# A change to a kernel

A Trainium2 kernel in raw Bass. Each change is traced through the code before it is run; then its result is given, and at the end why.

## The inputs

From the reference program:

~~~python
kernel_name = 'mk_gps_d1_gnn_r8_c18a45'
~~~

The reference program's inputs, by name, type and shape:

~~~text
x: float32 [6250, 256]
src: int32 [100000]
dst: int32 [100000]
L0_gnn_W1l: float32 [256, 256]
L0_gnn_b1: float32 [256]
L0_gnn_W1r: float32 [256, 256]
L0_gnn_W2l: float32 [256, 256]
L0_gnn_b2: float32 [256]
L0_gnn_W2r: float32 [256, 256]
L0_mix_Wqkv: float32 [768, 256]
L0_mix_ln1_g: float32 [256]
L0_mix_ln1_b: float32 [256]
L0_mix_W1: float32 [256, 256]
L0_mix_b1: float32 [256]
L0_mix_W2: float32 [256, 256]
L0_mix_b2: float32 [256]
L0_mix_ln2_g: float32 [256]
L0_mix_ln2_b: float32 [256]
L0_ffn_W1: float32 [256, 1024]
L0_ffn_b1: float32 [1024]
L0_ffn_Wg: float32 [1024, 8]
L0_ffn_bg: float32 [8]
L0_ffn_Wd: float32 [8, 1024, 256]
L0_ffn_bd: float32 [8, 256]
~~~

## The kernel

This version passes the check below. Parts that the changes do not touch are left out, as marked.

~~~python
from contextlib import ExitStack
import concourse.bass as bass
import concourse.mybir as mybir
F32, F16, BF16, I32 = mybir.dt.float32, mybir.dt.float16, mybir.dt.bfloat16, mybir.dt.int32
ALU, ACT, AX = mybir.AluOpType, mybir.ActivationFunctionType, mybir.AxisListType
P = 128
N, C, EDGES = 6250, 256, 100000
CH = C // P
TILES = -(-N // P)
LAST_ROWS = N - (TILES - 1) * P
SC = 4
SUPER = EDGES // (SC * P) + 2
PAD_NODE = TILES * P - 1
CHUNKS = -(-EDGES // P)
ITEMS = SUPER + TILES - 1
RING, RING2 = 8, 16
RINGS = RING, RING2
PACK = 4
HEADS, HD = 8, 32
HID, NE = 1024, 8
HJ = HID // P
SLOTS = (N + NE * (P - 1)) // P
EPS_LN, EPS_ATTN = 1e-5, 1e-6
ITEMS_A, ITEMS_B, ITEMS_2 = 3, 2, 5
NS = ITEMS_2
NO_ROW = 1 << 20
SPLIT_AT = 3
RB_SLOTS = 8
OB_SLOTS = 4
HROW = HID + C
assert SLOTS % RB_SLOTS == 0 and RB_SLOTS % OB_SLOTS == 0
OPENED = 16
assert ITEMS == TILES * (ITEMS_A + ITEMS_B) == TILES * ITEMS_2
GROUP = 7
assert TILES % GROUP == 0
HALVES = [(0, 4), (4, GROUP)]
# ... lines 37 to 42 stand in the diff
WALKS = ((0, ITEMS_A), (ITEMS_A * TILES, ITEMS_B), (0, ITEMS_2))
def rows(t):
    return slice((TILES - 1 - t) * P, (TILES - t) * P)
class Chain:
    def __init__(self, sem, names):
        self.sem, self.names, self.at = sem, list(names), 0
    def done(self, ins, name):
        assert self.names[self.at] == name
        self.at += 1
        ins.then_inc(self.sem, 1)
    def wait(self, eng, name):
        eng.wait_ge(self.sem, self.names.index(name) + 1)
class Turn:
    def __init__(self, eng, base, offsets, less=0, regs=None):
        self.base, self.less = base, less
        self.regs = regs or {o: eng.snap(eng.to_reg(base + o)) if o else base for o in offsets}
    def __add__(self, n):
        return Turn(None, self.base, (), self.less - n, self.regs)
    def __sub__(self, n):
        return self + -n
    def plus(self, n):
        n -= self.less
        return self.regs[n] if n in self.regs else self.base + n
def raw(i):
    return i.base - i.less if isinstance(i, Turn) and i.less else i.base if isinstance(i, Turn) else i
class Line:
    def __init__(self, sem, name, events, lead=0, shared={}):
        self.names, self.at, self.n = list(events), 0, len(events)
        assert len(set(self.names)) == self.n
        self.lead = {e: lead.get(e, 0) if isinstance(lead, dict) else lead for e in self.names}
        self.given = {e: n for e, n in self.lead.items() if n}
        self.sems = {}
        for e in self.names:
            self.sems[e], self.lead[e] = shared[e] if e in shared else (sem(f"{name}_{e}"), self.lead[e])
    def done(self, ins, name):
        assert self.names[self.at % self.n] == name, (self.names[self.at % self.n], name)
        self.at += 1
        ins.then_inc(self.sems[name], 1)
    def skip(self, eng, name):
        assert self.names[self.at % self.n] == name
        self.at += 1
        eng.sem_inc(self.sems[name], 1)
    def wait(self, eng, name, i, back=0):
# ... lines 86 to 97 left out
    def wait(self, eng, name, i, back=0):
# ... lines 99 to 107 left out
def build(nc, x, srcL, dstL, dst_tail, w, out):
    with ExitStack() as ctx:
# ... lines 110 to 115 left out
        xh_d = dram("xh_d", [TILES * P, 2 * C], F16)
        hh_d = dram("hh_d", [TILES * P, 2 * C], F16)
# ... lines 118 to 122 left out
        big = sb("big", [P, XN + RING * SC * C])
        ringf, late = big[:, XN:], big[:, XN + (RING - PACK) * SC * C:]
        G = ringf.bitcast(F16).rearrange("p (r j c) -> p r j c", r=RING, j=SC)
        G2 = big[:, 0:RING2 * SC * C].bitcast(F16).rearrange("p (r j c) -> p r j c", r=RING2, j=SC)
        GS = G, G2
        assert XN + (RING - PACK) * SC * C >= max(WD, RING2 * SC * C) and NE * C <= PACK * SC * C
        S = sb("S", [P, NS, SC, P], F16)
        edges = sb("edges", [P, 2, SUPER * SC])
# ... lines 131 to 136 left out
        ones16 = sb("ones16", [P, P], F16)
        zero16 = sb("zero16", [1, 2 * C], F16)
# ... lines 139 to 148 left out
        HL = sb("HL", [P, 2 * C], F16)
# ... lines 150 to 202 left out
        inflow = big[:, XN + 3 * SC * C:]
        assert (2 * GROUP + XBS) * C <= (RING - 3) * SC * C and max((1 + n) % RING for n in range(2)) < 3
        xhl = inflow.bitcast(F16).rearrange("p (a c) -> p a c", c=2 * C)[:, 0:2 * GROUP, :].rearrange("p (g s) c -> p g s c", g=2)
        xb = inflow[:, 2 * GROUP * C:(2 * GROUP + XBS) * C].rearrange("p (t c) -> p t c", c=C)
        def halves(i):
            g, u = divmod(i, GROUP)
            row = xhl[:, g % 2, GROUP - 1 - u, :]
            return row[:, 0:C], row[:, C:2 * C]
        st6 = sb("st6", [P, TILES, 6])
        mv = sb("mv", [P, TILES, 2])
        LG = sb("LG", [P, TILES, NE])
        ii, ik, it = sb("ii", [P, P + 3], I32), sb("ik", [P, 2 * P], I32), sb("it", [P, TILES], I32)
        iof, ikf, itf = sb("iof", [P, P + 3]), sb("ikf", [P, 2 * P]), sb("itf", [P, TILES])
        upper = sb("upper", [P, P], F16)
        scrap = sb("scrap", [1, 32], I32)
        ab = abuf.rearrange("p a c -> p (a c)")
        tl, klast, cmp = ab[:, 0:SUPER].bitcast(I32), ab[:, 256:256 + SUPER], ab[:, 512:512 + SUPER]
        tlf, tf = ab[:, 768:768 + SUPER], ab[:, 1024:1024 + 2 * P]
        fw, lastf = ab[0:1, 512 + SUPER:512 + SUPER + TILES], ab[0:1, 1280:1280 + 2 * P]
        ckc = sb("ckc", [P, 2])
        sd, rstd, shift = sb("sd", [P, TILES]), sb("rstd", [P, TILES]), sb("shift", [P, TILES])
        mx, nv, posi = sb("mx", [P, TILES]), sb("nv", [P, TILES]), sb("posi", [P, TILES], I32)
        TE = TILES * NE
        flat = edges.rearrange("p a b -> p (a b)")
        E1, E2 = (flat[:, n * TE:(n + 1) * TE].rearrange("p (t e) -> p t e", e=NE) for n in range(2))
        run = flat[:, 2 * TE:3 * TE + 1]
        upto, below = (run[:, n:n + TE].rearrange("p (e t) -> p e t", t=TILES) for n in (1, 0))
        rank = flat[:, 3 * TE + 2:4 * TE + 2].rearrange("p (e t) -> p e t", t=TILES)
        E16 = sb("E16", [P, NE, TILES], F16)
        w8, stp, ctf = sb("w8", [P, NE]), sb("stp", [P, NE]), sb("ctf", [P, NE])
        cti, start = sb("cti", [P, NE], I32), sb("start", [P, NE + 1])
        ete = sb("ete", [1, SLOTS, NE - 1])[:]
        etf, et = sb("etf", [1, SLOTS]), sb("et", [1, SLOTS], I32)
        prob = sb("prob", [P, TILES])
        OLS = [a[:, 0:GROUP * P].rearrange("p (t r) -> p t r", r=P)
               for a in (Gf, S.rearrange("p a b c -> p (a b c)").bitcast(F32))]
        RHS = [Gf[:, GROUP * (P + n * 3 * SLOTS):GROUP * (P + (n + 1) * 3 * SLOTS)].rearrange("p (t k s) -> p t k s", k=3, s=SLOTS)
               for n in range(2)]
        node_g, node_s = sb("node_g", [P, SLOTS], I32), sb("node_s", [P, SLOTS], I32)
        prob_s, place = sb("prob_s", [P, SLOTS]), sb("place", [P, SLOTS])
        RB = res.rearrange("p a c -> p (a c)")[:, 0:RB_SLOTS * HROW].rearrange("p (t c) -> p t c", c=HROW)
        o_sb = Gf[:, 0:OB_SLOTS * C].rearrange("p (t c) -> p t c", c=C)
        pb = [ctx.enter_context(nc.psum_tensor(f"bank{i}", [P, 512], F32)) for i in range(8)]
        AGG, CNT, FT, FO, B4, B5, B6, B7 = pb
        FH = FT[:, C:2 * C]
        FR = B7
        FU, FV = B5[:, C:2 * C], FT[:, C:2 * C]
        numbers_p, m_p = FO[:, 0:P], FO[:, C:2 * C]
# ... lines 251 to 256 stand in the diff
        d_w, d_w2, d_wd = d_x[:3]
        X_IN = 16 * GROUP
        d_g = [sem(f"d_g{r}") for r in range(RING2)]
        d_edges, d_bias, d_ck, s_gb2, d_fbd = (sem(n) for n in ("d_edges", "d_bias", "d_ck", "s_gb2", "d_fbd"))
        d_xst = [sem(f"d_xst{n}") for n in range(2)]
        d_x0 = sem("d_x0")
        d_h, d_q, d_lx, d_lq, d_store2 = (sem(n) for n in ("d_h", "d_q", "d_lx", "d_lq", "d_store2"))
# ... lines 264 to 269 stand in the diff
        passed = sem("passed")
        def hold(e):
            e.sem_inc(passed, 1)
        p_const, v_st = sem("p_const"), sem("v_st")
        v_var, a_sd, v_scale = sem("v_var"), sem("a_sd"), sem("v_scale")
        a_xn, a_hi, p_low, pe_norm, v_xnT = (sem(n) for n in ("a_xn", "a_hi", "p_low", "pe_norm", "v_xnT"))
        VI = Line(sem, "v_item", ["S"])
        PI = Line(sem, "pe_item", ["sum"], NS)
        s_sum = PI.sems["sum"]
        VM1 = Line(sem, "v_mean1", ["cnt", "rc", "lo", "mean"])
        AM1 = Line(sem, "a_meanT1", ["mT"], 1)
        VB1 = Line(sem, "v_hidden1", ["hi", "hlo"], 2)
        AH1 = Line(sem, "a_hiddenT1", ["hT"], 2)
        VR1 = Line(sem, "v_res1", ["res"], 4)
        AX1 = Line(sem, "a_xT1", ["xT"], 1)
        AR1 = Line(sem, "a_relu1", ["relu"], 2)
        PT1 = Line(sem, "pe_tr1", ["tr1"], 1)
        PH1 = Line(sem, "pe_h1", ["h"], 1)
        PB1 = Line(sem, "pe_hidden1", ["tr2", "r2"], {"tr2": 2, "r2": 3})
        VM2 = Line(sem, "v_mean2", ["lo", "mean"])
        AM2 = Line(sem, "a_meanT2", ["mT"], 1)
        VL2 = Line(sem, "v_lg2", ["lg"], 4)
        PT2 = Line(sem, "pe_tr2", ["tr1"])
        PO2 = Line(sem, "pe_o2", ["o"], 1)
        PX2 = Line(sem, "pe_x2", ["tr"])
        PG2 = Line(sem, "pe_hid2", ["h0", "h1"])
        PQ2 = Line(sem, "pe_hidT2", ["t0", "t1"])
        PL2 = Line(sem, "pe_lg2", ["lg"], 3)
        AT2 = Line(sem, "a_x2T", ["xT"], 2)
        AG2 = Line(sem, "a_hid2", ["g0", "g1"], 3)
        AH2 = Line(sem, "a_hidT2", ["e0", "e1"], 3)
        AXA = Line(sem, "a_xTA", ["xT"])
        AMA = Line(sem, "a_mixa", ["ek", "rk", "v", "eq", "rq"], {"v": 1})
        VMA = Line(sem, "v_mixa", ["one", "k", "q"], {"k": 1})
        PMA = Line(sem, "pe_mixa", ["kv", "q"])
        PAC = Line(sem, "pe_acc", ["acc"], 1)
        v_kv = Chain(sem("v_kv"), [f"s{i}" for i in range(20)])
        PMt = Line(sem, "pe_att", ["t"])
        PMB = Line(sem, "pe_mlp", ["tr", "w1", "w2"], {"tr": 1, "w1": 1, "w2": 2})
        AS2 = Line(sem, "a_s2", ["s2"], 2)
        AMB = Line(sem, "a_mlp", ["x1T0", "x1T1", "gl0", "gl1"], 1)
        VD = Line(sem, "v_ln", ["st2", "ag2", "den", "rc", "tz", "s", "st1", "ag1"] + chain_names("")
                  + ["n1", "n2", "res"])
        VX2 = Line(sem, "v_x2", ["x2"] + ln_names("G") + ["xf"], {"x2": 1, "xf": 2},
                   {"G" + n: (VD.sems[m], TILES + 2) for n, m in zip(ln_names(""), ["st1", "ag1"] + chain_names(""))})
        v_rt = Chain(sem("v_rt"), [f"s{i}" for i in range(200)])
        pe_rt, a_rt, s_et = sem("pe_rt"), sem("a_rt"), sem("s_et")
        VP = Loop(sem("v_perm"), [x + h for h in "01" for x in ("tile", "row")])
        GP = Loop(sem("p_perm"), [x + h for h in "01" for x in ("node", "prob")])
        PP = Loop(sem("pe_perm"), ["sum0", "sum1"])
        s_perm, s_fbd = sem("s_perm"), sem("s_fbd")
        assert RING2 - RING == RB_SLOTS
        d_rb = d_g[RING:]
        RB_BASE = [16 * sum(len(chunks(c)) for c in range(SUPER) if ring(1, c) == RING + u) for u in range(RB_SLOTS)]
        d_out = [sem(f"d_out{u}") for u in range(OB_SLOTS)]
        VT = Line(sem, "v_tailT", ["e1"], 2)
        VO = Line(sem, "v_out", ["o"], 2)
        AT = Line(sem, "a_tailT", ["e0"], 2)
        PT = Loop(sem("pe_tailT"), ["t0", "t1"])
        PY = Line(sem, "pe_y", ["y"], 2)
        def rstds(eng, line, i, p, n=1):
            var, v, y, c, d = (lnt[:, 1:2 * n:2], *(lnt[:, 2 * k:2 * k + n] for k in (2, 3, 4, 5)))
            k2 = 0.375 ** 0.5
            def step(ins, name):
                line.done(ins, p + name)
                line.wait(eng, p + name, i)
            step(eng.tensor_scalar(v, var, EPS_LN, None, ALU.add), "v")
            step(eng.tensor_scalar(y.bitcast(I32), v.bitcast(I32), -0.5, float(0x5F1FFFF9), ALU.mult, ALU.add), "y0")
            step(eng.scalar_tensor_tensor(c, y, -0.703952009, v, ALU.mult, ALU.mult), "a1")
            step(eng.tensor_tensor(d, c, y, ALU.mult), "b1")
            step(eng.scalar_tensor_tensor(y, d, 1.68191391, y, ALU.add, ALU.mult), "y1")
            step(eng.scalar_tensor_tensor(c, y, k2, v, ALU.mult, ALU.mult), "a2")
            step(eng.tensor_tensor(d, c, y, ALU.mult), "b2")
            step(eng.scalar_tensor_tensor(c, d, -1.25 / k2, d, ALU.add, ALU.mult), "c2")
            step(eng.scalar_tensor_tensor(y, c, 1.875, y, ALU.add, ALU.mult), "y2")
        def layer_norm(eng, line, i, p, x_in):
            line.done(eng.bn_stats(lnt[:, 16:22], x_in), p + "st")
            line.wait(eng, p + "st", i)
            hold(eng)
            line.done(eng.bn_aggr(lnt[:, 0:2], lnt[:, 16:22]), p + "ag")
            line.wait(eng, p + "ag", i)
            rstds(eng, line, i, p)
        def within(e, v, hi):
            return nc.s_assert_within(e.snap(v), 0, hi, skip_runtime_bounds_check_because="from the table of items, which "
                                      "counts at most SUPER superchunks and TILES tiles")
        class Walk:
            def __init__(self, e, body, n, nu, first):
                self.e, self.nu, self.u = e, nu, 0
                self.w = e.value_load(words[0:1, n, bass.ds(body, 1)])
                self.k = body * nu + first
                self.t, self.last = self.kept(self.w & 63, TILES - 1), None
                self.c = self.chunk()
            def kept(self, v, hi):
                e = self.e
                return nc.s_assert_within(e.snap(e.to_reg(v)), 0, hi, skip_runtime_bounds_check_because="from the table of "
                                          "items, which counts at most SUPER superchunks and TILES tiles")
            def chunk(self):
                return self.kept((self.t + (SUPER - 1 - self.u) - self.k) & 255, SUPER - 1)
# ... lines 368 to 371 left out
                self.last = self.kept((self.w >> (6 + self.u)) & 1, 1)
                self.u += 1
                self.t = self.kept(t + self.last, TILES - 1)
                if self.u < self.nu and self.c is not None:
                    self.c = self.chunk()
                return t, self.last
        class Ends(Walk):
            def chunk(self):
                return None
        class Chunks(Walk):
            def __init__(self, e, body, n, nu, first, layer):
                self.e, self.nu, self.ready, self.items, self.u = e, nu, 1 + layer * SUPER, 1 + layer * ITEMS, 0
                self.w = e.value_load(words[0:1, 3 + n, bass.ds(body, 1)])
                self.k = body * nu + first
                self.set_counts((self.w & 255) + self.ready)
            def set_counts(self, c):
                self.c, self.s = self.e.snap(self.e.to_reg(c)), self.e.snap(self.e.to_reg(self.k + (self.u + self.items)))
            def ends(self):
                k, c, self.u = self.k + self.u, self.c, self.u + 1
                stays = self.kept((self.w >> (7 + self.u)) & 1, 1)
                if self.u < self.nu:
                    self.set_counts(c + stays)
                return lambda: within(self.e, (k + self.ready - c) & 63, TILES - 1), stays
        def part(e, t, back, do):
            if isinstance(t, int):
                if 0 <= t - back < TILES:
                    do(t - back)
            elif back == 0:
                do(t)
            else:
                with e.If(t.base > back - 1):
                    do(t - back)
        def tile(e, t):
            if isinstance(t, int) or not t.less:
                return raw(t)
            return within(e, raw(t) & 63, TILES - 1 - t.less)
        def matmuls(eng, out_ap, pairs):
            for n, (a, b) in enumerate(pairs):
                ins = eng.matmul(out_ap, a, b, start=(n == 0), stop=(n == len(pairs) - 1))
            return ins
        def landed(layer, c):
            return 16 * sum(len(chunks(n)) for m in range(layer + 1) for n in range(SUPER)
                            if ring(m, n) == ring(layer, c) and (m < layer or n <= c))
        block = ctx.enter_context(nc.Block())
        @block.sync
        def _(e):
            for n, s in enumerate([d_h, d_q, d_sth]):
                e.dma_start(scrap[:, n:n + 1], dst_tail[0:1].unsqueeze(0)).then_inc(s, 3 * OPENED if s is d_h else OPENED)
            def load(g):
                for t in (*range(g * GROUP + 1, (g + 1) * GROUP), g * GROUP):
                    if t > 0:
                        e.dma_start(res[:, t, :], x[rows(t), :]).then_inc(d_x0 if 0 < t <= FIRST else d_x[g], 16)
                    else:
                        e.wait_ge(p_setup, 3)
                        e.dma_start(res[0:LAST_ROWS, t, :], x[(TILES - 1) * P:N, :]).then_inc(d_x[g], 16)
            for g in range(X_FIRST):
                load(g)
            e.wait_ge(s_ck, 1)
            e.dma_start(ck_d.rearrange("(p j) -> p j", j=2), ckc[:, 0:2]).then_inc(d_ck, 16)
            def half(a):
                return a.rearrange("(h p) o -> p h o", p=P)
            loads = [(wq, half(w["wqkvT"])[:, :, 0:C]), (wkv, half(w["wqkvT"])[:, :, C:3 * C]),
                     (w1r, half(w["w1rT"])), (w1l, half(w["w1lT"])), (w2r, half(w["w2rT"])),
                     (mw1, half(w["mw1T"])), (mw2, half(w["mw2T"])),
                     (lnT[:, 0:CH], w["ln1_gL"]), (lnT[:, CH:2 * CH], w["ln1_bL"]),
                     (lng2, w["ln2_g"].partition_broadcast(P)), (mb1, w["mb1L"])]
            loads2 = [(w2l, half(w["w2lT"])), (fw1, half(w["fw1"])), (fwg, w["fwg"].rearrange("(j p) e -> p j e", p=P))]
            for g in range(TILES // GROUP):
                for a, b in STORED if g + 1 < TILES // GROUP else LAST_STORED:
                    e.wait_ge(p_low, g * GROUP + b)
                    e.dma_start(xh_d[rows(g * GROUP + b - 1).start:rows(g * GROUP + a).stop, :].rearrange("(s p) c -> p s c", p=P),
                                xhl[:, g % 2, GROUP - b:GROUP - a, :]).then_inc(d_xst[g % 2], 16)
                if g == 0:
                    e.wait_ge(d_ck, 16)
                    e.dma_start(tv[:], ck_d.partition_broadcast(P)).then_inc(d_ck, 16)
                    e.wait_ge(v_dst, 1)
                    e.dma_start(srcx, srcL).then_inc(d_src, 16)
                if g + X_FIRST < TILES // GROUP:
                    load(g + X_FIRST)
                else:
                    for a, b in loads[3 * (g + X_FIRST - GROUP):3 * (g + X_FIRST - GROUP) + 3]:
                        e.dma_start(a[:] if not isinstance(a, bass.AP) else a, b).then_inc(d_w, 16)
            def relay(layer, c):
# ... lines 455 to 468 stand in the diff
                e.dma_start(wd[:, k:k + 1, :, :].rearrange("p a j c -> p (a j) c"),
                            w["fwd"][k:k + 1].rearrange("a (j p) c -> p (a j) c", p=P)).then_inc(d_wd, 16)
            for u in range(OB_SLOTS):
                e.wait_ge(d_out[u], 16 * (SLOTS // OB_SLOTS))
        @block.gpsimd
        def _(e):
            e.memset(res[:, 0, :], 0.0).then_inc(p_setup, 1)
            for c in range(2):
                rest = G[:, ring(0, c), len(chunks(c)):, :]
                e.memset(rest.bitcast(F32), 0.0).then_inc(p_setup, 1)
            e.iota(ii[:, 0:P], pattern=[[1, P]], base=0, channel_multiplier=0).then_inc(p_const, 1)
            e.iota(ii[:, P:P + 2], pattern=[[-1, 2]], base=ITEMS - 1, channel_multiplier=-2).then_inc(p_const, 1)
            e.iota(ii[:, P + 2:P + 3], pattern=[[1, 1]], base=0, channel_multiplier=1).then_inc(p_const, 1)
            e.iota(ik[:], pattern=[[1, 2 * P]], base=0, channel_multiplier=0).then_inc(p_const, 1)
            e.iota(it[:], pattern=[[-P, TILES]], base=(TILES - 1) * P, channel_multiplier=1).then_inc(p_const, 1)
            rest = bias_f[:, 3 * C:]
            def rest_step(n):
                k, part = divmod(n, 3)
                if n == 7:
                    e.tensor_copy(fbg, rest[:, HID:]).then_inc(p_setup, 1)
                elif n == 6:
                    e.tensor_copy(fb1, rest[:, 0:HID].rearrange("q (p j) -> q j p", j=HJ)).then_inc(p_setup, 1)
                elif part == 0:
                    e.tensor_copy(bias_t[:], rest).then_inc(p_setup, 1)
                elif part == 1:
                    e.tensor_tensor(bias_t[:], bias_t[:], minus[:, k:k + 1].to_broadcast([3, HID + NE]), ALU.mult).then_inc(p_setup, 1)
                else:
                    e.tensor_tensor(rest, rest, bias_t[:], ALU.add).then_inc(p_setup, 1)
                e.wait_ge(p_setup, n + 4)
            e.wait_ge(s_const, 1)
            e.wait_ge(d_bias, 16 * 6)
            for n in range(3):
                rest_step(n)
            for i in range(TILES):
                g, u = divmod(i, GROUP)
                e.wait_ge(a_hi, i + 1)
                hi, low = halves(i)
                e.tensor_tensor(low, xb[:, i % XBS, :], hi, ALU.subtract).then_inc(p_low, 1)
                if u == 1 and g < 5:
                    rest_step(g + 3)
            e.sem_inc(s_gb2, 1)
            for layer in range(2):
                table = (xh_d, hh_d)[layer]
                if layer == 0:
                    e.wait_ge(d_xst[1], 16 * len(STORED) * 3)
                    e.wait_ge(d_xst[0], 16 * (len(STORED) * 3 + len(LAST_STORED)))
                    e.wait_ge(pe_norm, TILES)
                else:
                    AX1.wait(e, "xT", TILES - 1)
                    for c in range(2):
                        e.memset(G2[:, ring(1, c), len(chunks(c)):, :].bitcast(F32), 0.0).then_inc(p_setup, 1)
                    e.wait_ge(d_h, 3 * OPENED + 16 * TILES)
                e.wait_ge(d_src, 16)
                for c in range(SUPER):
                    r = ring(layer, c)
                    if c == RING and layer == 0:
                        e.wait_ge(s_free, 1)
                    if c >= RINGS[layer]:
                        n, left = divmod(c - RINGS[layer], PACK)
                        if left == 0:
                            of = TILES - 1 - n
                            word = e.value_load(free_words[0:1, of:of + 1], min_val=0, max_val=(1 << 24) - 1)
# ... lines 531 to 537 stand in the diff
            e.wait_ge(d_sth, OPENED + 16 * TILES)
            for g in range(TILES // GROUP):
                RH = RHS[g % 2]
                for h, (a, b) in enumerate(HALVES):
                    VP.wait(e, f"tile{h}", g)
                    for k, (name, by) in enumerate((("node", itf), ("prob", prob))):
                        GP.done(e.tensor_tensor(RH[:, a:b, k, :], RH[:, a:b, 2, :], by[:, g * GROUP + a:g * GROUP + b].unsqueeze(2)
                                                .to_broadcast([P, b - a, SLOTS]), ALU.mult), f"{name}{h}")
            e.wait_ge(s_perm, 1)
            def gather_h(i):
                u = i % RB_SLOTS
                e.indirect_dma_start(RB[:, u, :], None, hx_d, bass.IndirectOffsetOnAxis(ap=node_g[:, i:i + 1], axis=0)
                                     ).then_inc(d_rb[u], 16)
            def scatter(i):
                u = i % OB_SLOTS
                e.indirect_dma_start(out, bass.IndirectOffsetOnAxis(ap=node_s[:, i:i + 1], axis=0),
                                     o_sb[:, u, :], None, bounds_check=N - 1, oob_is_err=False).then_inc(d_out[u], 16)
            for i in range(RB_SLOTS):
                gather_h(i)
            for i in range(SLOTS):
                VO.wait(e, "o", i)
                scatter(i)
                if i + RB_SLOTS < SLOTS:
                    gather_h(i + RB_SLOTS)
        @block.vector
        def _(e):
            n_setup = [0]
            def step(ins):
                v_setup.done(ins, f"s{n_setup[0]}")
                v_setup.wait(e, f"s{n_setup[0]}")
                n_setup[0] += 1
            for l in (PI, AM1, VB1, AH1, VR1, AX1, AR1, PT1, PH1, PB1, AM2, VX2, VL2, PO2, PL2, AT2, AG2, AH2, AMA, VMA, PAC,
                      PMB, AS2, AMB, VO, VT, AT, PY):
                for n, lead in l.given.items():
                    e.sem_inc(l.sems[n], lead)
            e.wait_ge(p_const, 5)
            step(e.tensor_copy(iof[:, 0:P + 3], ii[:]))
            step(e.tensor_scalar(ident[:], iof[:, 0:P], iof[:, P + 2:P + 3], None, ALU.is_equal))
            step(e.tensor_scalar(upper[:], iof[:, 0:P], iof[:, P + 2:P + 3], None, ALU.is_gt))
# ... lines 577 to 583 left out
            e.sem_inc(s_const, 1)
            step(e.tensor_copy(ikf[:], ik[:]))
            step(e.tensor_copy(itf[:], it[:]))
            step(e.tensor_scalar(vmask[:], itf[:], float(N), None, ALU.is_lt))
            def stats(g):
                for i in range(g * GROUP, (g + 1) * GROUP):
# ... lines 590 to 596 left out
                    e.bn_stats(st6[:, t, :], res[:, t, :]).then_inc(v_st, 1)
                e.wait_ge(v_st, (g + 1) * GROUP)
                for i in range(g * GROUP, (g + 1) * GROUP):
                    e.bn_aggr(mv[:, i, :], st6[:, i, :]).then_inc(v_var, 1)
                e.wait_ge(v_var, (g + 1) * GROUP)
            def scales(g):
                of = slice(g * GROUP, (g + 1) * GROUP)
                e.wait_ge(a_sd, g + 2)
                step(e.reciprocal(rstd[:, of], sd[:, of]))
                e.scalar_tensor_tensor(shift[:, of], mv[:, of, 0], -1.0, rstd[:, of], ALU.mult, ALU.mult).then_inc(v_scale, 1)
            def item_counts():
                e.wait_ge(d_edges, 32)
                step(e.tensor_scalar(tl, tv.bitcast(I32)[:, 0:SUPER], 7, None, ALU.logical_shift_right))
                step(e.tensor_copy(tlf, tl))
                step(e.tensor_tensor(klast, tlf, ikf[:, 0:SUPER], ALU.add))
                for j in range(2):
                    step(e.tensor_scalar(cmp[:, 0:SUPER - 1], klast[:, 0:SUPER - 1], iof[:, P + j:P + j + 1], None, ALU.is_ge))
                    step(e.tensor_reduce(ckc[:, j:j + 1], cmp[:, 0:SUPER - 1], AX.X, ALU.add))
                e.sem_inc(s_ck, 1)
            def frees():
                step(e.tensor_scalar(fw, last_t[:, :, PACK - 1], -1.0, float((TILES - 1) * sum(64 ** n for n in range(PACK))),
# ... lines 618 to 621 left out
                e.sem_inc(s_free, 1)
            last_t = tlf[0:1, 0:PACK * TILES].rearrange("p (g r) -> p g r", r=PACK)
            def table_start():
                e.wait_ge(d_ck, 32)
# ... lines 626 to 637 left out
            def table_starts(n):
                first, nu = WALKS[n]
                ls = of_item(lastf, first, nu)
                step(e.tensor_scalar(fw, of_item(tv[0:1], first, nu)[:, :, 0], float(sum(256 << u for u in range(nu))), None, ALU.add))
# ... lines 642 to 648 left out
            def extras(g):
                if g == 0:
                    item_counts()
                    step(e.tensor_copy(dst, dsti))
                    e.sem_inc(v_dst, 1)
                if g == 1:
                    e.wait_ge(d_bias, 16 * 6)
                    step(e.tensor_tensor(bias_f[:, C:2 * C], bias_f[:, C:2 * C], b2_f[:], ALU.add))
                    split_gb(0)
                if g == 2:
                    split_gb(1)
                    step(e.tensor_copy(bias[:, 0:3 * C], gbs))
                    e.sem_inc(s_gb2, 1)
# ... lines 662 to 692 left out
            e.sem_inc(s_tab, 1)
            def split(line_step, parts, left, t):
# ... lines 695 to 697 left out
                for to, of in parts:
                    line_step(e.tensor_copy(to, of))
            e.wait_ge(s_gb2, 2)
            step(e.memset(xnS, 0.0))
            def one_hot(walk, layer):
                k, t, c = walk.here()
                e.wait_ge(s_sum, k + (layer * ITEMS + NS + 1 - walk.nu))
                VI.done(e.scalar_tensor_tensor(
                    S[:, walk.u, :, :], dst[:, bass.ds(c * SC, SC)].unsqueeze(2).to_broadcast([P, SC, P]),
                    tv[:, bass.ds(k, 1)], numbers_p.unsqueeze(1).to_broadcast([P, SC, P]),
                    ALU.subtract, ALU.is_equal), "S")
            def one_hots(body, n, nu, first, layer):
                walk, out = Walk(e, body, n, nu, first), []
                for u in range(nu):
                    one_hot(walk, layer)
# ... lines 713 to 715 left out
            def tile_mean(line, t):
                rc = RC[:, bass.ds(raw(t), 1)]
# ... lines 718 to 720 left out
            def res_tile(t):
                return res[:, bass.ds(tile(e, t), 1), 0:C].rearrange("p a c -> p (a c)")
            def finish1(t, g, mix_done):
                def mean_of(t):
                    PI.wait(e, "sum", g)
                    VM1.done(e.tensor_scalar(cntv[:], CNT[:, 0:1], 1.0, None, ALU.max), "cnt")
                    VM1.wait(e, "cnt", t)
                    VM1.done(e.reciprocal(RC[:, bass.ds(raw(t), 1)], cntv[:]), "rc")
# ... lines 729 to 740 left out
                if isinstance(t, int):
                    part(e, t, 0, mean_of)
                    part(e, t, 3, residual)
                    part(e, t, 2, hidden)
# ... lines 745 to 752 left out
            for first, i in turns(e, TILES):
# ... lines 754 to 757 left out
                VMA.done(e.tensor_copy(v1[:, :, P:P + 1], vmask[:, bass.ds(raw(i), 1)].unsqueeze(1).to_broadcast([P, CH, 1])), "one")
# ... lines 759 to 773 left out
            for h in range(CH):
                acc = B6[:, h * (P + 1):(h + 1) * (P + 1)]
                for q in range(P // HD):
                    a = slice(q * HD, (q + 1) * HD)
# ... lines 778 to 791 left out
            def to_stats(i, first, second, items):
# ... lines 793 to 814 left out
                step("s", at(lambda: e.scalar_tensor_tensor(m_s[:], xnS, rstd[:, bass.ds(raw(i), 1)], m_p, ALU.mult, ALU.add)))
# ... lines 816 to 859 left out
            def finish2(t, g):
                def mean_of(t):
                    PI.wait(e, "sum", g)
# ... lines 863 to 870 left out
                def logits(t):
                    PL2.wait(e, "lg", t)
                    VL2.done(e.tensor_copy(LG[:, bass.ds(tile(e, t), 1), :].rearrange("p a e -> p (a e)"), B6[:, 0:NE]), "lg")
                if isinstance(t, int):
                    part(e, t, 0, mean_of)
                    part(e, t, 1, x2)
                    part(e, t, 3, logits)
# ... lines 878 to 900 left out
            for n in range(2):
                a = slice(n * (NE * C // 2), (n + 1) * (NE * C // 2))
                split(step, [(fbd.rearrange("p e c -> p (e c)")[:, a], fbd_f[:, a])], fbd_f[:, a], fbd_t)
            e.sem_inc(s_fbd, 1)
# ... lines 905 to 928 left out
            e.sem_inc(s_lmax, 1)
# ... lines 930 to 934 left out
            e.sem_inc(s_onehot, 1)
# ... lines 936 to 957 left out
            for g in range(TILES // GROUP):
                OL, RH = OLS[g % 2], RHS[g % 2]
                for h, (a, b) in enumerate(HALVES):
                    n = b - a
                    def of(t, width):
# ... lines 963 to 965 left out
                    if g > 1:
                        PP.wait(e, f"sum{h}", g, 2)
                    VP.done(e.tensor_tensor(RH[:, a:b, 2, :], numbers(SLOTS), of(nv, SLOTS), ALU.is_equal), f"tile{h}")
                    VP.done(e.tensor_tensor(OL[:, a:b, :], numbers(P), of(mx, P), ALU.is_equal), f"row{h}")
# ... lines 970 to 975 left out
            e.sem_inc(s_perm, 1)
# ... lines 977 to 980 left out
            e.sem_inc(s_et, 1)
# ... lines 982 to 986 left out
            def result(i, u, turn):
                PY.wait(e, "y", i)
                if turn is not None:
                    e.wait_ge(d_out[u % OB_SLOTS], turn)
                    hold(e)
                VO.done(e.scalar_tensor_tensor(o_sb[:, u % OB_SLOTS, :], (B6, FT)[u % 2][:, 0:C],
                                               prob_s[:, bass.ds(i, 1)], RB[:, u, HID:HROW], ALU.mult, ALU.add), "o")
            per = 16 * (RB_SLOTS // OB_SLOTS)
            for first, jj in turns(e, SLOTS // RB_SLOTS):
                for u in range(RB_SLOTS):
                    i = jj * RB_SLOTS + u
# ... lines 998 to 1004 left out
                    elif not first:
                        result(i - 1, RB_SLOTS - 1, jj * per - 16)
            result(SLOTS - 1, RB_SLOTS - 1, 16 * (SLOTS // OB_SLOTS) - 16)
        @block.scalar
        def _(e):
            e.dma_start(tv.bitcast(I32)[:, 0:SUPER], dst_tail.partition_broadcast(P)).then_inc(d_edges, 16)
            e.dma_start(dsti, dstL).then_inc(d_edges, 16)
            for a, b in [*((bias_f[:, n * C:n * C + C], w[b].partition_broadcast(3)) for n, b in enumerate(("gb1", "gb2", "mb2"))),
# ... lines 1013 to 1015 left out
                e.dma_start(a, b).then_inc(d_bias, 16)
# ... lines 1017 to 1019 left out
            def spread(g):
                e.wait_ge(v_var, (g + 1) * GROUP)
                of = slice(g * GROUP, (g + 1) * GROUP)
                e.activation(sd[:, of], mv[:, of, 1], ACT.Sqrt, bias=epsb[:, 0:1]).then_inc(a_sd, 1)
            spread(0)
            for i in range(TILES):
                g, u = divmod(i, GROUP)
# ... lines 1027 to 1031 left out
                of = {"scale": rstd[:, i:i + 1], "bias": shift[:, i:i + 1]}
                e.activation(xb[:, i % XBS, :], res[:, i, :], ACT.Identity, **of).then_inc(a_xn, 1)
                if g > 1 and u == 0:
                    e.wait_ge(d_xst[g % 2], 16 * len(STORED) * (g // 2))
                e.activation(halves(i)[0], res[:, i, :], ACT.Identity, **of).then_inc(a_hi, 1)
# ... lines 1037 to 1042 left out
            def xT_copy(line, dst_ap, i):
                line.done(e.activation(dst_ap, xnT[:, :, bass.ds(raw(i) * P, P)], ACT.Copy), "xT")
            def finish1(t):
# ... lines 1046 to 1049 left out
                def store(t):
                    VB1.wait(e, "hlo", t)
                    at = rows(t).start if isinstance(t, int) else within(e, (TILES - 1 + t.less) * P - t.base * P, (TILES - 1) * P)
                    e.dma_start(hh_d[bass.ds(at, P), :], HL[:]).then_inc(d_h, 16)
# ... lines 1054 to 1059 left out
                if isinstance(t, int):
                    part(e, t, 1, meanT)
                    part(e, t, 2, hiddenT)
                    part(e, t, 1, relu)
                    part(e, t, 0, lambda t: xT_copy(AX1, xTs[:], t))
                    part(e, t, 2, store)
# ... lines 1066 to 1086 left out
            with e.Fori(0, TILES) as n:
# ... lines 1088 to 1096 left out
                with e.If(n < TILES - 1):
                    AXA.done(e.activation(xTm, xnT[:, :, bass.ds(within(e, n + 1, TILES - 1) * P, P)], ACT.Copy), "xT")
# ... lines 1099 to 1102 left out
                e.dma_start(qT_d[bass.ds(n * P, P), :], qb).then_inc(d_q, 16)
            e.wait_ge(d_q, OPENED + 16 * TILES)
            def load_b(i):
                if isinstance(i, int) and i == 0:
                    e.dma_start(xnS[0:LAST_ROWS, :], x[(TILES - 1) * P:N, :]).then_inc(d_lx, 16)
                else:
                    at = rows(i).start if isinstance(i, int) else within(e, (TILES - 1 + i.less) * P - i.base * P, (TILES - 2) * P)
                    e.dma_start(xnS, x[bass.ds(at, P), :]).then_inc(d_lx, 16)
                q = i * P if isinstance(i, int) else within(e, raw(i), TILES - 1) * P
                e.dma_start(qS, qT_d[bass.ds(q, P), :].rearrange("p (h t) -> p h t", h=CH)).then_inc(d_lq, 16)
# ... lines 1113 to 1117 left out
            def turn_b(i, stage):
                if stage >= 2:
# ... lines 1120 to 1122 left out
                if stage >= 1 and stage <= 3:
# ... lines 1124 to 1127 left out
                if stage <= 2:
                    walk = Ends(e, raw(i), 1, ITEMS_B, TILES * ITEMS_A)
                    finishes(walk, 1)
                if stage >= 1 and stage <= 3:
# ... lines 1132 to 1134 left out
                if stage <= 2:
                    finishes(walk, ITEMS_B - 1)
                if stage < 2:
                    next_loads(i)
                elif stage == 2:
# ... lines 1140 to 1153 left out
            def finish2(t):
# ... lines 1155 to 1174 left out
                def store(t):
                    VX2.wait(e, "x2", t)
                    e.dma_start(hx_d[rows(t), HID:HROW], res[:, bass.ds(t, 1), :].rearrange("p a c -> p (a c)")
                                ).then_inc(d_store2, 16)
                part(e, t, 1, meanT)
                part(e, t, 2, xT)
                part(e, t, 3, hiddenT)
                part(e, t, 2, hid)
                part(e, t, 1, store)
# ... lines 1184 to 1194 left out
        def _(e):
# ... lines 1196 to 1213 left out
            def add_item(walk, layer):
                slot = within(e, walk.c % RINGS[layer], RINGS[layer] - 1)
                e.wait_ge(s_ready, walk.c)
                e.wait_ge(VI.sems["S"], walk.s)
                for j in range(SC):
                    if layer == 0:
                        e.matmul(CNT[:, 0:1], S[:, walk.u, j, :], ones16[:, 0:1], start=False, stop=False,
                                 skip_group_check=True)
                    ins = e.matmul(AGG[:], S[:, walk.u, j, :], GS[layer][:, bass.ds(slot, 1), j, :].rearrange("p a c -> p (a c)"),
                                   start=False, stop=False, skip_group_check=True)
                PI.done(ins, "sum")
# ... lines 1225 to 1228 left out
            def finish1(t):
# ... lines 1230 to 1258 left out
                if isinstance(t, int):
                    part(e, t, 2, tr2)
                    part(e, t, 1, out1)
                    part(e, t, 2, r2)
                    part(e, t, 0, tr1)
# ... lines 1264 to 1274 left out
            def add_items(walk, n, layer, finish):
                for u in range(n):
                    add_item(walk, layer)
# ... lines 1278 to 1300 left out
            def turn_b(i, stage):
                mlp = stage in (1, 2, 3)
                if stage <= 2:
# ... lines 1304 to 1311 left out
                if stage <= 2:
# ... lines 1313 to 1319 left out
                if stage <= 2:
                    add_items(walk, ITEMS_B - 1, 0, finish1)
                if mlp:
                    AMB.wait(e, "gl1", i - 1)
                    AS2.wait(e, "s2", i - 2) if stage > 1 else None
                    out2 = [(hTm[:, h, :], mw2[:, h, :], B6[:, 0:C]) for h in range(CH)] + [(ones3[:], mb2, B6[:, 0:C])]
                    out2 += [(x1T[:, h, :], ident[:], B6[:, h * P:(h + 1) * P]) for h in range(CH)]
                    for n, (a, b, o) in enumerate(out2):
# ... lines 1328 to 1337 left out
            def finish2(t):
# ... lines 1339 to 1345 left out
                def hidden(t):
                    AT2.wait(e, "xT", t)
                    for b in range(2):
                        n = slice(b * 512, b * 512 + 512)
# ... lines 1350 to 1371 left out
                if isinstance(t, int):
                    part(e, t, 2, trx)
                    part(e, t, 3, hiddenT)
                    part(e, t, 1, out2)
                    part(e, t, 2, hidden)
                    part(e, t, 3, logits)
                    part(e, t, 0, tr1)
                else:
# ... lines 1380 to 1387 left out
                    with e.If(t.base < 3):
                        part(e, t, 2, trx)
                        part(e, t, 1, out2)
                        part(e, t, 2, hidden)
# ... lines 1392 to 1403 left out
            for g in range(TILES // GROUP):
                OL, RH = OLS[g % 2], RHS[g % 2]
                for h, (a, b) in enumerate(HALVES):
                    VP.wait(e, f"row{h}", g)
# ... lines 1408 to 1411 left out
                    PP.done(ins, f"sum{h}")
# ... lines 1413 to 1415 left out
            def slotT(i, u, turn):
                e.wait_ge(d_rb[u], turn * 16 + (16 + RB_BASE[u]))
# ... lines 1418 to 1423 left out
            def y(i, u, ex):
                VO.wait(e, "o", i, 2)
                acc = (B6, FT)[u % 2][:, 0:C]
                for j in range(HJ):
# ... lines 1428 to 1431 left out
                    e.matmul(acc, (HT, HT2)[u % 2][:, j, :], wd[:, bass.ds(ex, 1), j, :].rearrange("p a c -> p (a c)"),
                             start=(j == 0), stop=False)
                PY.done(e.matmul(acc, ones3[:], fbd[:, bass.ds(ex, 1), :].rearrange("p a c -> p (a c)"),
                                 start=False, stop=True), "y")
            def expert(i):
                return e.value_load(et[0:1, bass.ds(i, 1)], min_val=0, max_val=NE - 1)
            for first, jj in turns(e, SLOTS // RB_SLOTS):
                for u in range(RB_SLOTS):
                    i = jj * RB_SLOTS + u
# ... lines 1441 to 1443 left out
                    if before:
                        y(i - 1, (u - 1) % RB_SLOTS, ex)
            y(SLOTS - 1, RB_SLOTS - 1, expert(SLOTS - 1))
def kernel(**inputs):
# ... lines 1448 to 1451 left out
    pad = SUPER * SC * P - EDGES
    src = np.concatenate([a["src"], np.zeros(pad, np.int32)])
    dst = np.concatenate([a["dst"], np.full(pad, PAD_NODE, np.int32)])
    laid = {
        "x": a["x"],
        "srcL": src.reshape(SUPER * SC, P).T, "dstL": dst.reshape(SUPER * SC, P).T,
        "dst_tail": dst[SC * P - 1::SC * P],
# ... lines 1459 to 1472 left out
    out = nc.dram_tensor("out_0_dram", (N, C), F32, kind="ExternalOutput").ap()
    build(nc, ap.pop("x"), ap.pop("srcL"), ap.pop("dstL"), ap.pop("dst_tail"), ap, out)
    r = run_bass_kernel_spmd(nc, [arrays], core_ids=[0])
    return r.results[0]["out_0_dram"]
~~~

## The check

Each version is built for the chip and then run in the instruction-level simulator with its race detector on. The run must end, and the outputs must be finite and agree with the reference within bounds. A version can fail by a data race, a semaphore race, a deadlock, NaN or inf, wrong values, a read of memory that it has not written, or a refusal by the build. The simulator fills memory that was never written with NaN and refuses most reads of bytes that still belong to an earlier tile.

## Change 1, to the kernel above

~~~diff
--- before.py
+++ after.py
@@ -37,6 +37,9 @@
 STORED = [(0, 2), (2, 4), (4, GROUP)]
 LAST_STORED = [(0, 2), (2, 4), (4, 6), (6, GROUP)]
 XBS = 6
+SP_ROWS = 8
+SP_TURNS = P // SP_ROWS
+SP_CHUNKS = (SUPER - 1) // (SP_TURNS + 1)
 AHEAD = 2
 X_FIRST = 4
 FIRST = 3
@@ -251,6 +254,12 @@
         def chunks(c):
             first = (SUPER - 1 - c) * SC
             return range(min(first, CHUNKS), min(first + SC, CHUNKS))
+        def by_row(c):
+            return c > 0 and c % (SP_TURNS + 1) == 0 and c // (SP_TURNS + 1) <= SP_CHUNKS
+        def gathered(c):
+            return chunks(c)[:-1] if by_row(c) else chunks(c)
+        stage = [st6.rearrange("p t k -> p (t k)").bitcast(F16)[:, 0:2 * C], ik.bitcast(F16)[:, 0:2 * C]]
+        row_src = ii[0:1, 0:P]
         def ring(layer, c):
             return (layer * SUPER + 1 + c) % RINGS[layer]
         d_x = [sem(n) for n in ("d_x0_w", "d_x1_w2", "d_x2_wd", "d_x3", "d_x4", "d_x5", "d_x6")]
@@ -264,6 +273,8 @@
         d_sth = sem("d_sth")
         s_ready = sem("s_ready")
         d_src, v_dst = sem("d_src"), sem("v_dst")
+        d_row, ROW_BASE = (d_ck, d_edges), 32
+        d_row_src, ROW_SRC_BASE = d_src, 16
         p_setup = sem("p_setup")
         v_setup = Chain(sem("v_setup"), [f"s{i}" for i in range(200)])
         s_tab, s_const, s_ck, s_lmax, s_onehot, s_free = (sem(n) for n in ("s_tab", "s_const", "s_ck", "s_lmax", "s_onehot", "s_free"))
@@ -455,14 +466,50 @@
                 if landed(layer, c):
                     e.wait_ge(d_g[ring(layer, c)], landed(layer, c))
                 e.sem_inc(s_ready, 1)
-            for c in range(SUPER):
-                relay(0, c)
+            def load_row_src(k, h):
+                layer, q = divmod(k, SP_CHUNKS)
+                if layer < 2:
+                    n = chunks((q + 1) * (SP_TURNS + 1))[-1]
+                    part = slice(h * (P // 2), (h + 1) * (P // 2))
+                    e.dma_start(row_src[:, part], srcL[part, n:n + 1].rearrange("p o -> o p"),
+                                allow_slow_non_contiguous=True).then_inc(d_row_src, 16)
+            def load_rows(layer, q, turn):
+                k = layer * SP_CHUNKS + q
+                h = 2 * turn // SP_TURNS
+                if 2 * turn % SP_TURNS == 0:
+                    e.wait_ge(d_row_src, ROW_SRC_BASE + 16 * (2 * k + h + 1))
+                _, of = nc.values_load_multi_w_load_instructions(
+                    row_src[:, turn * SP_ROWS:(turn + 1) * SP_ROWS], engines=[mybir.EngineType.SP], min_val=0, max_val=N - 1,
+                    skip_runtime_bounds_check_because="a source node of an edge")
+                for p, row in enumerate(of, turn * SP_ROWS):
+                    e.dma_start(stage[k % 2][p:p + 1, :], (xh_d, hh_d)[layer][bass.ds(row, 1), :]).then_inc(d_row[k % 2], 16)
+                if 2 * (turn + 1) % SP_TURNS == 0:
+                    load_row_src(k + 1, h)
+            def place_rows(layer, q, c):
+                k = layer * SP_CHUNKS + q
+                r = ring(layer, c)
+                e.wait_ge(d_row[k % 2], ROW_BASE + 16 * P * (k // 2 + 1))
+                e.wait_ge(d_g[r], landed(layer, c) - 16 * len(gathered(c)))
+                e.dma_start(GS[layer][:, r, chunks(c)[-1] % SC, :], stage[k % 2]).then_inc(d_g[r], 16)
+            def relays(layer):
+                for c in range(SUPER):
+                    if by_row(c):
+                        place_rows(layer, c // (SP_TURNS + 1) - 1, c)
+                    relay(layer, c)
+                    q, turn = divmod(c, SP_TURNS + 1)
+                    if q < SP_CHUNKS and turn < SP_TURNS:
+                        load_rows(layer, q, turn)
+            e.wait_ge(d_xst[1], 16 * len(STORED) * 3)
+            e.wait_ge(d_xst[0], 16 * (len(STORED) * 3 + len(LAST_STORED)))
+            e.wait_ge(d_src, 16)
+            for h in range(2):
+                load_row_src(0, h)
+            relays(0)
             PMB.wait(e, "w2", TILES - 1)
             VD.wait(e, "res", TILES + 1)
             for a, b in loads2:
                 e.dma_start(a[:] if not isinstance(a, bass.AP) else a, b).then_inc(d_w2, 16)
-            for c in range(SUPER):
-                relay(1, c)
+            relays(1)
             e.wait_ge(s_sum, NS + 2 * ITEMS)
             AG2.wait(e, "g1", TILES - 1)
             for k in range(NE):
@@ -531,7 +578,7 @@
                         held = within(e, (word >> (6 * left)) & 63, TILES - 1)
                         e.wait_ge(s_sum, held + (c + NS + 1 - RINGS[layer] + layer * ITEMS))
                         hold(e)
-                    for n in chunks(c):
+                    for n in gathered(c):
                         e.indirect_dma_start(GS[layer][:, r, n % SC, :], None, table,
                                              bass.IndirectOffsetOnAxis(ap=srcx[:, n:n + 1], axis=0)).then_inc(d_g[r], 16)
             e.wait_ge(d_store2, 16 * TILES)
~~~

### Trace

1. The diff, hunk by hunk.
- Constants: SP_ROWS=8, SP_TURNS=128/8=16, SUPER=100000//512+2=197, SP_CHUNKS=196//17=11.
- Helpers: `by_row(c)` holds for c=17,34,...,187. `gathered(c)` drops the last chunk there. `stage` views `st6` and `ik`, and `row_src` views `ii[0:1, 0:P]`.
- Semaphores: `d_row=(d_ck, d_edges)` with base 32, and `d_row_src=d_src` with base 16. None are new.
- Sync: `load_row_src`, `load_rows`, `place_rows` and `relays`, with three waits before layer 0.
- GpSimd: the gather loop runs over `gathered(c)`.

2. Do shapes and places fit? `st6` is 49*6=294 fp32 per partition, or 588 fp16, and 512 are used. `ik` is 256 int32, exactly 512 fp16. At c=17, first=(196-17)*4=716, so chunks are 716..719, GpSimd gathers 716..718, and 719%4=3 is the slot column filled by `place_rows`. At c=187, first=36 and chunk 39 goes by row. Every by_row c has four chunks. DRAM rows of 512 fp16 match one partition of `stage`. This closes.

3. Are the old contents of the borrowed buffers finished? `ii` and `ik` are read by `step(e.tensor_copy(iof...` and `step(e.tensor_copy(ikf[:], ik[:]))`, and each step waits for itself. `st6` is last read by `bn_aggr`, counted on `v_var`. Sync first waits for all `d_xst` stores. Those follow `p_low`, which follows `a_hi`, whose activation needs `rstd` and `shift` computed after `v_var`. Closed for layer 0; no later printed use of the three buffers appears.

4. Totals on `d_g`. For c=17 in layer 0, three gathers add 48 and the placed DMA adds 16, together the 64 that `landed` counts. `relay` waits for that full sum. `RB_BASE` counts whole chunks, still right. With P as the total from earlier rounds, `landed - 16*len(gathered(c))` is P+64-48=P+16. That proves at least one increment of the new round has come, so GpSimd has passed its slot-free wait. However, three gathers are in flight on that semaphore, and any mix of their increments reaches P+16. The data placed does not depend on which gather came, so memory order holds, but the wait is one that different increments can meet.

5. Deadlock? GpSimd issues the gathers of c=17 after the item of c-8 is summed, which needs `s_ready` only for earlier chunks, already relayed. Rows k are fully issued by c=17k+15, before `place_rows` at 17(k+1). For k=0, `d_row` asks 32+2048=2080, and exactly 32 plus 128 DMAs of 16 arrive. For k=21 on `d_edges` it is 32+2048*11=22560, again the full count. This closes.

6. Is `stage[k%2]` overwritten too early? `place_rows` is followed at once by `relay`, which waits for `d_g` including the placed DMA. Rows k+2 come later. Closed by `e.wait_ge(d_g[ring(layer, c)], landed(layer, c))`.

7. Shared `d_src`. The table load gives 16, and sync waits for 16 before any row-source load, so GpSimd's wait for 16 is settled by the table alone. `d_ck` is different: vector's `e.wait_ge(d_ck, 32)` waits for the `tv` load, while sync never waits for 32 before row DMAs increment the same semaphore. Whether vector is past that wait before the last `scales` is decided in lines left out, so nothing is concluded there.

8. Row sources: does the wait prove that half 0 landed? Before layer 0, `for h in range(2): load_row_src(0, h)` issues two DMAs, each +16 on `d_src`, with no wait between them. At turn 0, `e.wait_ge(d_row_src, ROW_SRC_BASE + 16 * (2 * k + h + 1))` waits for 32, while the value can climb to 48. Eight increments from half 0 and eight from half 1 reach 32 with half 0 incomplete. The Trainium skill's DMA page states this case: two DMAs in flight on one semaphore can pass a wait before the earlier has landed, and completion is not FIFO per issuing engine.

9. Is that only a start effect? At turn 7, `2*(7+1)%16==0` issues half 0 of k=1 before turn 8 waits for 48. Issued by then: 16 table + 16 + 16 + 16 = 64. Half 0 of k=1 can stand in for half 1 of k=0. At turn 15, half 1 of k=1 is issued, and turn 0 of k=1 waits for 64 with 80 issued. In counts the pattern repeats for every k up to the last; for k=21 no next load exists and turn 8 waits for the full sum. The values loaded become DRAM row indices at once, so a stale or unlanded `row_src` picks wrong rows.

10. By contrast, are the passing waits of full sums? `d_xst` is split in two by `g % 2`, and each wait there asks the whole issued total. `d_x0` is split off for the first tiles, `d_g` has one semaphore per slot, and `d_out` one per output slot. The printed waits on DMA semaphores ask for everything in flight. The halves of `row_src` break this.

11. WAR on `row_src`: half 0 is reloaded after the value loads of turn 7 have been issued on sync, into columns 0..63 while turns 8..15 read 64..127. The disjoint columns leave only the register loads just before, on the same sequencer that issues the DMA. No fault is found there.

12. Layer 1: are `hh_d` stores done before rows are read? ACT stores with `d_h`, and GpSimd waits for `3 * OPENED + 16 * TILES`. Sync waits for `PMB` w2 and `VD` res only. `relay(1, 0)` has ring 198%16=6 and no chunks in c=0, so it waits for layer 0 counts already reached. Then `load_rows(1, 0, 0)` reads eight rows of `hh_d`. From c=1 on, `relay(1, 1)` needs a layer 1 gather, issued after the `d_h` wait. So only the first eight rows may race the last store, rows 0..127. Whether a left-out wait on `d_h` in vector covers the final store cannot be read. This is a possible data race, met much later.

13. Weighing. The earliest fault on printed lines is the first `d_row_src` wait at 32, with two 16-count DMAs in flight. It is certain by construction. The `d_g` wait for P+16 is a second ambiguous wait, and the missing `d_h` wait in layer 1 is a later and less certain race. If the detector counts increments of one queue as ordered, the version could still run through with correct values. The forecast is a semaphore race at the row-source wait.

Verdict before the run: it fails with a semaphore race (chance of passing: 35 in 100).

### Result

The version failed with a semaphore race.

~~~text
SemaphoreRace: SP (I-181) waits for semaphore $138 d_src >= 32, which can be met by SP (I-169) (incremented it to 32) and also by SP (I-170) (incremented it to 48): on hardware the wait may pass after either.
~~~

## Trying a fix

Step 8 names it: I-169 and I-170 are the two first `load_row_src` DMAs on `d_src`, and I-181 is the wait for 32. Each half gets its own semaphore; finished `d_xst[1]` serves. Steps 4, 7 and 12 leave open waits, mended as well.

~~~diff
--- before.py
+++ after.py
@@ -275,5 +275,5 @@
         d_src, v_dst = sem("d_src"), sem("v_dst")
         d_row, ROW_BASE = (d_ck, d_edges), 32
-        d_row_src, ROW_SRC_BASE = d_src, 16
+        d_row_src, ROW_SRC_BASE = (d_src, d_xst[1]), (16, 16 * len(STORED) * 3)
         p_setup = sem("p_setup")
         v_setup = Chain(sem("v_setup"), [f"s{i}" for i in range(200)])
@@ -473,10 +473,10 @@
                     part = slice(h * (P // 2), (h + 1) * (P // 2))
                     e.dma_start(row_src[:, part], srcL[part, n:n + 1].rearrange("p o -> o p"),
-                                allow_slow_non_contiguous=True).then_inc(d_row_src, 16)
+                                allow_slow_non_contiguous=True).then_inc(d_row_src[h], 16)
             def load_rows(layer, q, turn):
                 k = layer * SP_CHUNKS + q
                 h = 2 * turn // SP_TURNS
                 if 2 * turn % SP_TURNS == 0:
-                    e.wait_ge(d_row_src, ROW_SRC_BASE + 16 * (2 * k + h + 1))
+                    e.wait_ge(d_row_src[h], ROW_SRC_BASE[h] + 16 * (k + 1))
                 _, of = nc.values_load_multi_w_load_instructions(
                     row_src[:, turn * SP_ROWS:(turn + 1) * SP_ROWS], engines=[mybir.EngineType.SP], min_val=0, max_val=N - 1,
@@ -490,5 +490,5 @@
                 r = ring(layer, c)
                 e.wait_ge(d_row[k % 2], ROW_BASE + 16 * P * (k // 2 + 1))
-                e.wait_ge(d_g[r], landed(layer, c) - 16 * len(gathered(c)))
+                e.wait_ge(d_g[r], landed(layer, c) - 16)
                 e.dma_start(GS[layer][:, r, chunks(c)[-1] % SC, :], stage[k % 2]).then_inc(d_g[r], 16)
             def relays(layer):
@@ -503,4 +503,6 @@
             e.wait_ge(d_xst[0], 16 * (len(STORED) * 3 + len(LAST_STORED)))
             e.wait_ge(d_src, 16)
+            for s in d_row:
+                e.wait_ge(s, ROW_BASE)
             for h in range(2):
                 load_row_src(0, h)
@@ -510,4 +512,5 @@
             for a, b in loads2:
                 e.dma_start(a[:] if not isinstance(a, bass.AP) else a, b).then_inc(d_w2, 16)
+            e.wait_ge(d_h, 3 * OPENED + 16 * TILES)
             relays(1)
             e.wait_ge(s_sum, NS + 2 * ITEMS)
~~~

Each half now has one load in flight, and its next load follows the wait. Sync has waited for all 144 on `d_xst[1]`, so later increments follow those that older waits count. The `d_g` wait asks for all three gathers; the `d_ck`, `d_edges` and `d_h` waits ask for full totals. No semaphore is added. Left-out uses of the borrowed buffers or semaphores remain the main risk, a modest one. Chance of passing: 82 in 100.

The patched version stopped with an error in the simulator.

~~~text
RuntimeError: Attempt to update semaphore #109 d_g2 but it's being used by a software dma
~~~

### A second try, on top of the first

The first fault is gone: no `d_src` race is reported, and one that it hid shows. In layer 0, `ring(0, 17)` is (1 + 17) % 8 = 2, so `d_g2` is the semaphore of the first by-row chunk. Its three gathers come from the Pool queue, which is software DMA, and `place_rows`, added by the change, lets a sync DMA increment the same semaphore. The simulator refuses that mix even behind the wait for all three gathers. The placing DMA, on sync, needs a semaphore that no software DMA uses. `d_row[k % 2]` serves: its 128 rows have landed, and the next rows on it come later. Each round then adds 16 * 129, sync waits for the copy before `s_ready`, and `landed` and `RB_BASE` must count `gathered` instead of `chunks`.

~~~diff
--- before.py
+++ after.py
@@ -332,5 +332,5 @@
         assert RING2 - RING == RB_SLOTS
         d_rb = d_g[RING:]
-        RB_BASE = [16 * sum(len(chunks(c)) for c in range(SUPER) if ring(1, c) == RING + u) for u in range(RB_SLOTS)]
+        RB_BASE = [16 * sum(len(gathered(c)) for c in range(SUPER) if ring(1, c) == RING + u) for u in range(RB_SLOTS)]
         d_out = [sem(f"d_out{u}") for u in range(OB_SLOTS)]
         VT = Line(sem, "v_tailT", ["e1"], 2)
@@ -422,5 +422,5 @@
             return ins
         def landed(layer, c):
-            return 16 * sum(len(chunks(n)) for m in range(layer + 1) for n in range(SUPER)
+            return 16 * sum(len(gathered(n)) for m in range(layer + 1) for n in range(SUPER)
                             if ring(m, n) == ring(layer, c) and (m < layer or n <= c))
         block = ctx.enter_context(nc.Block())
@@ -489,7 +489,9 @@
                 k = layer * SP_CHUNKS + q
                 r = ring(layer, c)
-                e.wait_ge(d_row[k % 2], ROW_BASE + 16 * P * (k // 2 + 1))
-                e.wait_ge(d_g[r], landed(layer, c) - 16)
-                e.dma_start(GS[layer][:, r, chunks(c)[-1] % SC, :], stage[k % 2]).then_inc(d_g[r], 16)
+                placed = ROW_BASE + 16 * (P + 1) * (k // 2 + 1)
+                e.wait_ge(d_row[k % 2], placed - 16)
+                e.wait_ge(d_g[r], landed(layer, c))
+                e.dma_start(GS[layer][:, r, chunks(c)[-1] % SC, :], stage[k % 2]).then_inc(d_row[k % 2], 16)
+                e.wait_ge(d_row[k % 2], placed)
             def relays(layer):
                 for c in range(SUPER):
~~~

On printed lines every `d_g` semaphore now has Pool gathers alone, and its totals follow `gathered`. The first round on `d_row` asks for 32 + 2048 rows, then 16 more for the copy; the last reaches 32 + 11 * 2064 = 22736. Rows of the second next group are issued after the copy is awaited, so nothing else is in flight. A left-out use of `d_g` counts, or of the borrowed buffers, is the remaining risk. Chance of passing: 83 in 100.

The patched version passed the check.

The run confirms that separate semaphores for the halves, `d_row` for the copy and recounted `d_g` totals pass together; the patched version was not run on a chip. The patch cures both reported faults and keeps the by-row path. It gives up the overlap of the placing copy with its chunk's gathers. The need for the added `d_ck`, `d_edges` and `d_h` waits is not proven. The first try took left-out uses for its main risk, but its run stopped on a printed line, the copy in `place_rows`. In the second try's "32 + 2048 rows", 2048 is a count of increments: 128 rows of 16 each.

## Why change 1 failed

The rule behind the first message is that an increment which a wait does not count must be ordered after the wait or after the increments that it counts. I-170 was ordered after neither. The Trainium skill's DMA page gives the mechanism: the engines finish independently, so a later DMA's early completions can fill an earlier one's count. Before the change the printed lines put one DMA, the table load, on `d_src`.

The second fault is a refusal by the simulator: it did not let a sync DMA increment a semaphore that Pool's software DMAs use. No run shows what a chip does with that mix. Before the change the printed lines let only Pool gathers increment `d_g`.

A chip could be harmed by the first fault: half 0 of `row_src` may still hold the iota values 0 to 63, which are legal indices, so wrong rows would be gathered with no error (not run).

The trace in hindsight. The forecast was right, and step 8 decided it with the exact pair: wait 32, issued up to 48. The result settles step 13's doubt, "If the detector counts increments of one queue as ordered": it does not. Step 13's "the version could still run through with correct values" is false even under that condition, because the copy on `d_g2` would have been refused. Step 4 totals `d_g` correctly but passes over who increments it: Pool gathers and a sync DMA, which the first try's run refused. Its ambiguous wait at P+16 was never reached by a message, and the patched version waits for all three gathers. That wait also contradicts step 10's "The printed waits on DMA semaphores ask for everything in flight". Steps 7 and 12 rested on left-out lines; the patched version adds waits for both.

To carry over. When DMAs share a semaphore, compare each wait's value with the total that may be issued before the wait passes. If that total is larger, let the wait ask for all of it, order the surplus DMAs after the wait or after the increments that it counts, or give them another semaphore. When it borrows a semaphore, check also which kind of queue already increments it.
